# A change to a kernel

A Trainium2 kernel in raw Bass. Each change is traced through the code before it is run; then its result is given, and at the end why.

## The kernel

This version passes the check below. Parts that the changes do not touch are left out, as marked.

~~~python
from contextlib import ExitStack
import concourse.bass as bass
from concourse import mybir
ALU = mybir.AluOpType
ACT = mybir.ActivationFunctionType
F32 = mybir.dt.float32
F32R = mybir.dt.float32r
BF16 = mybir.dt.bfloat16
F16 = mybir.dt.float16
I32 = mybir.dt.int32
U32 = mybir.dt.uint32
X = mybir.AxisListType.X
RMAX = bass.bass_isa.ReduceOp.max
P = 128
KIB = 1024
# ... lines 16 to 18 left out
def build(nc, ins, out):
    x_d, src_d, dst_d = ins["x"], ins["src"], ins["dst"]
    N, D = x_d.shape
    E = src_d.shape[0]
    NT = N // P
    KD = D // P
# ... lines 25 to 28 left out
    TOPK = 2
    HEADS, CH1 = ins["L1_gnn_att_src1"].shape
    CH2 = ins["L1_gnn_att_src2"].shape[1]
    F1 = HEADS * CH1
    KF = F1 // P
    EC = 4
    EP = EC * P
    EQ = E // EP
    assert E % EP == 0 and EQ <= P and N == 8 * P
    ctx = ExitStack()
    with ctx:
        used = []
        def sem(name):
            used.append(nc.alloc_semaphore(name))
            return used[-1]
# ... lines 44 to 49 left out
        def place(name, shape, dt, at):
            return nc.alloc_sbuf_tensor_at(name, shape, dt, offset=BASE + at)
# ... lines 52 to 54 left out
        PS = ctx.enter_context(nc.psum_tensor("PS", [P, 8, 512], F32))
        x = place("x_res", [P, NT, D], F32, 0)
        xln = place("xln", [P, NT, D], F32, 16 * KIB)
        xT = place("xT", [P, KD, N], F32, 32 * KIB)
# ... lines 59 to 61 left out
        ident = place("ident", [P, P], F32, 98 * KIB)
        onesb = place("onesb", [P, P], BF16, 98 * KIB + 512)
        before = place("before", [P, P], BF16, 98 * KIB + 768)
# ... lines 65 to 84 left out
        def bcast(v, n):
            return v.rearrange("(o n) -> o n", o=1).to_broadcast([P, n])
        def within(value, least, most):
            return nc.s_assert_within(value, least, most,
                                      skip_runtime_bounds_check_because="it follows from the loop's bounds")
# ... lines 90 to 96 stand in the diff
            with nc.Block() as block:
                @block.vector
                def _(dve):
                    n = [0]
                    def link(ins):
                        n[0] += 1
                        ins.then_inc(s_chain, 1)
                        dve.wait_ge(s_chain, n[0])
                    if loaded is not None:
                        dve.wait_ge(loaded, 16)
                    for t in range(NT):
                        last = dve.bn_stats(st[:, t, :], src[:, t, :])
                    link(last)
                    for t in range(NT):
                        last = dve.bn_aggr(mv[:, t, :], st[:, t, :])
# ... lines 112 to 119 left out
                    for t in range(NT):
                        dve.tensor_scalar(xln[:, t, :], src[:, t, :], mv[:, t, 0:1], rs[:, t:t + 1],
# ... lines 122 to 127 stand in the diff
                        act.wait_ge(s_turned, t + 1)
                        act.copy(xT[:, :, t * P:(t + 1) * P],
# ... lines 130 to 135 stand in the diff
                            pe.wait_ge(s_moved, t - 1)
                        for k in range(KD):
                            last = pe.transpose(PS[:, t % 2, k * P:(k + 1) * P], xln[:, t, k * P:(k + 1) * P],
                                                ident[:])
                        last.then_inc(s_turned, 1)
# ... lines 141 to 162 left out
        rows = place("rows", [1, 6, NT], F32, 206 * KIB + 256)
# ... lines 164 to 168 left out
        def by_tile(a, t):
            return a[:, :, t * P:(t + 1) * P]
# ... lines 171 to 176 left out
        s_chain, s_chp = sem("prep_chain"), sem("prep_chain_pool")
        s_stat, s_sqrt, s_rs, s_norm = (sem("ln0_" + k) for k in ("stat", "sqrt", "rs", "norm"))
        s_xt, s_xtm, s_h0, s_hi0, s_lo0 = (sem("h0_" + k) for k in ("turned", "moved", "sum", "hi", "lo"))
# ... lines 180 to 182 left out
            def _(sp):
                sp.dma_start(dstq[:], dst_d.rearrange("(q e) -> q e", e=EP)).then_inc(s_in_e, 16)
                sp.dma_start(srcq[:], src_d.rearrange("(q e) -> q e", e=EP)).then_inc(s_in_e, 16)
                sp.dma_start(x[:], x_d.rearrange("(t p) d -> p t d", p=P)).then_inc(s_in_x, 16)
                sp.dma_start(W0[:], ins["L0_gnn_W"].rearrange("(k p) n -> p k n", p=P)).then_inc(s_in_w, 16)
                sp.dma_start(b0[:], bcast(ins["L0_gnn_b"], D)).then_inc(s_in_w, 16)
                sp.dma_start(wdiff[:], bcast(ins["L0_gnn_diffusion_weights"], STEPS + 1)).then_inc(s_in_w, 16)
# ... lines 190 to 426 left out
        lo = [place("lo0", [P, NT, D], F32R, 128 * KIB), place("lo1", [P, NT, D], F32R, 32 * KIB)]
        acc = place("acc", [P, NT, D], F32, 176 * KIB)
        least1 = place("least1", [P, 2, N], F32, 192 * KIB)
        cur = place("cur", [P, 2, D], F32, 202 * KIB)
        phase()
# ... lines 432 to 440 stand in the diff
                    pool.tensor_scalar(least1[:, s % 2, :], CT[:, s, :], 1.0, None, ALU.max).then_inc(s_one, 1)
                    pool.tensor_scalar(CT[:, s, :], CT[:, s, :], 0.0, NEG, ALU.is_equal, ALU.mult
                                       ).then_inc(s_none, 1)
            @block.tensor
            def _(pe):
                for i in range(1, STEPS + 1):
# ... lines 447 to 449 left out
                    for t in range(NT):
# ... lines 451 to 459 left out
                        mm.then_inc(s_sum, 1)
            @block.scalar
            def _(act):
                for i in range(1, STEPS + 1):
                    for t in range(NT):
                        n = (i - 1) * NT + t
                        act.wait_ge(s_sum, n + 1)
# ... lines 467 to 513 left out
        def routing(name, X0, K, logits_w, bias_d, b2_d, flat, NB, xs, xln, xT, sb, prefetch, vectors=None):
            s_w, s_log, s_logm, s_exp, s_pick = (sem(f"{name}_{k}") for k in ("w", "logits", "moved", "exp", "pick"))
            s_rank, s_pos, s_jt, s_sc, s_behind = (sem(f"{name}_{k}") for k in ("rank", "pos", "jtab", "scattered", "behind"))
            s_chain, s_lead, s_gate = sem(name + "_chain"), sem(name + "_lead"), sem(name + "_gate")
# ... lines 518 to 521 left out
            sw, swT, cnt, nb, cum, beg = sb["sw"], sb["swT"], sb["cnt"], sb["nb"], sb["cum"], sb["beg"]
            first, more, off, offo, nbi = sb["first"], sb["more"], sb["off"], sb["offo"], sb["nbi"]
            G, MG, pos, posi = sb["G"], sb["MG"], sb["pos"], sb["posi"]
            jtab, c0, c1, own, owni, start, starti = (
                sb[k] for k in ("jtab", "c0", "c1", "own", "owni", "start", "starti"))
# ... lines 527 to 549 stand in the diff
                            pool.indirect_dma_start(xs, bass.IndirectOffsetOnAxis(posi[:, t, k:k + 1], 0),
                                                    xln[:, t, :], None).then_inc(s_sc, 16)
                    pool.wait_ge(s_sc, 16 * NT * K)
                @block.tensor
                def _(pe):
                    pe.wait_ge(s_w, 48)
                    for t in range(NT):
                        if t >= 2:
                            pe.wait_ge(s_logm, t - 1)
                        for k in range(KD):
                            mm = pe.matmul(PS[:, t % 2, 0:X0], xT[:, k, t * P:(t + 1) * P], wg[:, k, :],
# ... lines 561 to 568 stand in the diff
                        for j in range(min(t, NT)):
# ... lines 570 to 580 left out
                def _(act):
                    if K == 1:
                        act.wait_ge(s_lead, 1)
                        act.activation(sb["gate"][:], sm[:], ACT.Exp).then_inc(s_gate, 1)
                    for t in range(NT if K > 1 else 0):
                        act.wait_ge(s_ready, t + 1)
# ... lines 587 to 593 stand in the diff
                def _(dve):
                    n = [0]
                    def link(ins):
                        n[0] += 1
                        ins.then_inc(s_chain, 1)
                        dve.wait_ge(s_chain, n[0])
                    dve.wait_ge(s_w, 48)
# ... lines 601 to 634 left out
                    def summed(dst, src):
                        link(dve.tensor_tensor_scan(dst[:], src[:], src[:], 0.0, ALU.add, ALU.bypass))
# ... lines 637 to 675 left out
                        link(dve.tensor_copy(sb["rowsi"][:], beg[:]))
# ... lines 677 to 701 left out
        def router_buffers(tag, X0, K, NB, flat, at, scratch=None):
            NO = NB if flat else NB - X0
# ... lines 704 to 715 left out
            for group in (names, passing):
                if group is passing:
                    made["end"] = at
                    at = at if scratch is None else scratch[0]
                for k, (shape, dt) in group.items():
                    if k == "c0" and scratch is not None:
                        at = scratch[1]
# ... lines 723 to 732 left out
        r0 = router_buffers("r0", NX0, TOPK, NB0, False, 176 * KIB, (102 * KIB, 199 * KIB + 512))
        assert r0["end"] <= 199 * KIB + 512, r0["end"] / 1024
        WR = 8
        w1r = place("w1r", [P, WR, KD, H], F32, 112 * KIB)
        w2r = place("w2r", [P, WR, HC, D], F32, 144 * KIB)
        s_w0, s_w1 = ([lasting(f"x{n}_w{j}") for j in range(WR)] for n in (0, 1))
# ... lines 739 to 840 stand in the diff
        xgT = place("xgT", [P, 2, KD, P], F32, 42 * KIB)
        hT = place("hT", [P, 2, HC, P], F32, 110 * KIB)
        yo = place("yo", [P, 4, D], F32, 199 * KIB + 512)
# ... lines 844 to 853 left out
        def loop(eng, body):
            for j in range(WR):
                body(j, 0, j, False)
            with eng.Fori(1, NX0 // WR - 1) as g:
                for j in range(WR):
# ... lines 859 to 871 stand in the diff
                return slice(e, e + 1) if isinstance(e, int) else bass.ds(e, 1)
            with nc.Block() as block:
                @block.gpsimd
                def _(pool):
# ... lines 876 to 878 left out
                    LAG = 6
                    def fetch(e):
                        wait(pool, s_t, e - 3)
                        pool.indirect_dma_start(xg[:, e % 4, :], None, xs[0:rows, :], bass.IndirectOffsetOnAxis(
                            picked[:, e:e + 1], 0), bounds_check=rows - 1, oob_is_err=False).then_inc(s_xg[e % 4], 16)
                    def store(e):
                        pool.wait_ge(s_ym, e + 1)
                        pool.indirect_dma_start(ys[0:rows, :], bass.IndirectOffsetOnAxis(picked[:, e:e + 1], 0),
                                                yo[:, e % 4, :], None, bounds_check=rows - 1, oob_is_err=False
                                                ).then_inc(s_ys[e % 4], 16)
                    pool.wait_ge(s_clear, 1)
                    for e in range(blocks + LAG):
                        if e < blocks:
# ... lines 892 to 902 stand in the diff
                            sp.dma_start(xg[:, j % 4, :], xs[bass.ds(first_row(sp, table, e, rows), P), :]
                                         ).then_inc(s_xg[j % 4], 16)
                        ahead = e + WR // 2
                        if not isinstance(e, int):
                            ahead = within(sp.snap(ahead), 0, blocks - 1)
# ... lines 908 to 916 left out
                def _(pe):
                    pe.wait_ge(s_b1, 16)
# ... lines 919 to 921 left out
                    mm.then_inc(s_b1t, 1)
                    def turn(e, g, j):
                        pe.wait_ge(s_xg[j % 4], (g * (WR // 4) + j // 4 + 1) * 16)
# ... lines 925 to 954 left out
                def _(act):
# ... lines 956 to 977 left out
                    if picked is None:
                        store(blocks - 1, (blocks - 1) % 4)
                        act.wait_ge(s_ys[0], 16 * (blocks + 1))
                @block.vector
                def _(dve):
                    def turned(e, j):
                        dve.wait_ge(s_t, e + 1)
                        wait(dve, s_h, e - 1)
                        dve.tensor_copy(xgT[:, j % 2, :, :].rearrange("p k n -> p (k n)"), PS[:, j % 2, :]
                                        ).then_inc(s_tm, 1)
# ... lines 988 to 995 left out
                    def body(e, g, j, last):
                        if not last:
                            turned(e + 1, (j + 1) % 4)
                        if not (isinstance(e, int) and e == 0):
                            moved(e - 1, g * (WR // 4) + (j - 1) // 4, (j + 3) % 4)
                    loop(dve, body)
# ... lines 1002 to 1008 stand in the diff
        s_t, s_tm, s_h, s_hm, s_y, s_ym = (sem("x1_" + k) for k in ("t", "tm", "h", "hm", "y", "ym"))
        with nc.Block() as block:
# ... lines 1011 to 1017 left out
            def _(sp):
                def body(j):
# ... lines 1020 to 1022 left out
                    sp.dma_start(w1r[:, 0, :, :], ins["L0_ffn_W1"][bass.ds(e, 1)].rearrange(
                        "o (k p) h -> p (o k) h", p=P)).then_inc(s_w, 16)
                    sp.dma_start(w2r[:, 0, :, :], ins["L0_ffn_W2"][bass.ds(e, 1)].rearrange(
                        "o (k p) h -> p (o k) h", p=P)).then_inc(s_w, 16)
# ... lines 1027 to 1053 left out
            def _(act):
                def body(j):
                    e = act.value_load(owni[0:1, bass.ds(j, 1)], min_val=0, max_val=NX0 - 1)
                    act.wait_ge(s_h, j + 1)
                    for c in range(HC):
                        a = act.activation(hT[:, 0, c, :], PS[:, 2, c * P:(c + 1) * P], ACT.Relu,
                                           bias=b1T[:, c, bass.ds(e, 1)])
                    a.then_inc(s_hm, 1)
                each(act, body)
            @block.vector
            def _(dve):
                def body(j):
                    dve.wait_ge(s_t, j + 1)
                    dve.tensor_copy(xgT[:, 0, :, :].rearrange("p k n -> p (k n)"), PS[:, 0, :]).then_inc(s_tm, 1)
                    dve.wait_ge(s_y, j + 1)
                    dve.tensor_copy(yo[:, 0, :], PS[:, 4, :]).then_inc(s_ym, 1)
                each(dve, body)
# ... lines 1071 to 1077 stand in the diff
        W1t = [place("W1t0", [P, KD, FH1], F32, 161 * KIB), place("W1t1", [P, KD, FH1 // 2], F32, 169 * KIB),
               place("W1t2", [P, KD, FH1 // 2], F32, r0["M_at"])]
# ... lines 1080 to 1084 left out
        nmr2 = place("nmr2", [P, NT], F32, 97 * KIB + 448)
        st2 = place("st2", [P, NT, 6], F32, 97 * KIB + 480)
# ... lines 1087 to 1093 stand in the diff
        with nc.Block() as block:
# ... lines 1095 to 1101 stand in the diff
                sp.dma_start(W1t[2][:], W_d[:, :, FH1 + FH1 // 2:F1]).then_inc(s_w1t, 16)
            @block.gpsimd
            def _(pool):
                def gather(t):
                    if t >= 4:
                        pool.wait_ge(s_sum, t - 3)
# ... lines 1108 to 1138 stand in the diff
                        mm = pe.matmul(PS[:, 7, t * 2 * HEADS:(t + 1) * 2 * HEADS], xT[:, k, own], v1[:, k, :],
                                       start=(k == 0), stop=(k == KD - 1))
# ... lines 1141 to 1158 left out
            def _(act):
                def h_moved(t):
                    act.wait_ge(s_h, t + 1)
                    act.copy(h1[:, t, 0:HEADS // 2, 0:CH1],
                             PS[:, 4 + t % 2, :].rearrange("p (h c) -> p h c", c=CH1)).then_inc(s_hm, 1)
                    act.wait_ge(s_hq, t + 1)
                    q = slice(t % 2 * FH1 // 2, (t % 2 + 1) * FH1 // 2)
                    act.copy(h1[:, t, HEADS // 2:HEADS // 2 + 2, 0:CH1],
                             PS[:, 6, q].rearrange("p (h c) -> p h c", c=CH1)).then_inc(s_hqm, 1)
                def root(t):
# ... lines 1169 to 1187 stand in the diff
                def link(ins):
                    n[0] += 1
                    ins.then_inc(s_chain, 1)
                    dve.wait_ge(s_chain, n[0])
# ... lines 1192 to 1195 left out
                    link(dve.reciprocal(u, s))
                    link(dve.tensor_scalar(u, u, v, s, ALU.mult, ALU.add))
# ... lines 1198 to 1204 stand in the diff
                    dve.scalar_tensor_tensor(o, yb[:, t % 4, 1, :], top[:, t, 1:2], o, ALU.mult, ALU.add
                                             ).then_inc(s_sum, 1)
                    dve.wait_ge(s_sum, t + 1)
                    link(dve.bn_stats(st[:, t, :], o))
                    link(dve.bn_aggr(mv[:, t, :], st[:, t, :]))
                    dve.tensor_scalar(one(ve, t), mv[:, t, 1:2], LN_EPS, None, ALU.add).then_inc(s_stat, 1)
# ... lines 1211 to 1223 stand in the diff
                    dve.tensor_scalar(one(ve2, t), mv2[:, t, 1:2], LN_EPS, None, ALU.add).then_inc(s_stat2, 1)
                def scaled(t):
                    dve.wait_ge(s_sqrt2, t + 1)
                    rooted(one(ve2, t), one(sq2, t), one(tq2, t))
                    link(dve.tensor_scalar(one(tq2, t), one(tq2, t), 0.5, None, ALU.mult))
                    link(dve.reciprocal(one(rs2, t), one(tq2, t)))
                    dve.scalar_tensor_tensor(one(nmr2, t), mv2[:, t, 0:1], -1.0, one(rs2, t), ALU.mult, ALU.mult
# ... lines 1231 to 1242 stand in the diff
        as02 = place("as02", [P, NT, HEADS], F32, 97 * KIB + 256)
# ... lines 1244 to 1265 left out
        def attend(tag, KI, CH, xT, W, W_d, v, h, bias_d, adr, qdr, final):
            F = HEADS * CH
# ... lines 1268 to 1277 left out
            if final:
                UNITS = [[(t, 0, slice(0, FH), slice(0, FH))] for t in range(NT)] + quarters
                H0 = 6
                H_AT = (0, 1), (0, 3), (1, 1), (1, 5), (2, 1), (2, 5), (3, 5), (4, 1), (4, 5), (5, 1)
            else:
# ... lines 1283 to 1291 stand in the diff
                    if hd < HEADS - 2:
# ... lines 1293 to 1297 left out
            EARLY = 5
# ... lines 1299 to 1313 stand in the diff
                bias = place(tag + "_bias", [P, F], F32, 16 * KIB)
# ... lines 1315 to 1318 left out
            s_w = [sem(f"{tag}_w{j}") for j in range(2)]
# ... lines 1320 to 1327 left out
            s_bias, s_relu, s_sum, s_all, s_exp, s_O, s_ev, s_tr, s_xm, s_chain = (
                sem(f"{tag}_{k}") for k in ("bias", "relu", "sum", "scores", "exp", "O", "ev", "tr", "xm", "chain"))
            s_oT, s_z, s_ze, s_ln = (sem(f"{tag}_{k}") for k in ("oT", "z", "ze", "ln"))
            with nc.Block() as block:
                @block.sync
                def _(sp):
                    for half in range(2 if final else 0):
                        sp.dma_start(W[half][:], W_d.rearrange(
                            "(k p) n -> p k n", p=P)[:, :, half * FH:(half + 1) * FH]).then_inc(s_w[half], 16)
                    if not final:
                        with nc.allow_non_contiguous_dma(reason="one value per head and partition"):
                            sp.dma_start(b1T2[:], bias_d.rearrange("(h c) -> c h", c=CH)).then_inc(s_bias, 16)
# ... lines 1340 to 1475 left out
                def _(dve):
# ... lines 1477 to 1526 left out
                        maxed(1, t)
# ... lines 1528 to 1534 stand in the diff
                    normed(HEADS - 1)
                    if final:
                        dve.wait_ge(s_ev, HEADS * EVS)
                        dve.wait_ge(s_bias, 16)
# ... lines 1539 to 1547 left out
                        for t in range(NT):
                            last = dve.scalar_tensor_tensor(x[:, t, :], zo[:, t, :], ve[:, t:t + 1], x[:, t, :],
# ... lines 1550 to 1552 left out
                def _(pe):
# ... lines 1554 to 1613 left out
                    def rows(hd, moved):
# ... lines 1615 to 1621 left out
                    def turned(hd, half, moved):
                        pe.wait_ge(s_ev, EVS * (hd + 1))
                        wait(pe, s_xm, 2 * hd + half)
                        pe.wait_ge(s_hm, moved)
                        for d in range(NT // 2):
                            mm = pe.transpose(PS[:, 3, d * P:(d + 1) * P], o1[:, half * NT // 2 + d, :], ident[:])
                        mm.then_inc(s_tr, 1)
                    def q_row(hd):
                        pe.wait_ge(s_q, hd + 1)
                        pe.wait_ge(s_bm, 1)
                        for t in range(NT):
                            mm = pe.matmul(PS[:, 2 + t // 4, (t % 4) * P:(t % 4 + 1) * P],
                                           q4[:, hd % 2, t:t + 1].to_broadcast([P, P]), ident[:], start=True, stop=True)
                        mm.then_inc(s_q0, 1)
                    a_row(0)
                    if final:
                        pe.wait_ge(s_w[0], 16)
                    for i in range(H0):
# ... lines 1640 to 1647 stand in the diff
                    pe.wait_ge(s_q0m, 1)
                    pe.wait_ge(s_ones, 1)
                    turns = 0
                    for k in range(PAIRS):
# ... lines 1652 to 1655 left out
                        if (hd, s) in H_AFTER:
                            wait(pe, s_hm, H_AFTER[hd, s])
# ... lines 1658 to 1695 left out
        s_zb, s_bias, s_sum, s_add, s_out = [sem(f"f_zb{t}") for t in range(NT)], sem("f_bias"), sem("f_sum"), sem("f_add"), sem("f_out")
        with nc.Block() as block:
            @block.sync
            def _(sp):
                for t in range(NT):
                    sp.wait_ge(s_add, t + 1)
                    sp.dma_start(out[t * P:(t + 1) * P, :], x[:, t, :]).then_inc(s_out, 16)
                sp.wait_ge(s_out, 16 * NT)
            @block.gpsimd
            def _(pool):
                for t in range(NT):
                    pool.indirect_dma_start(zb[:, t, :], None, ys_dram[1][0:N, :],
                                            bass.IndirectOffsetOnAxis(r1["posi"][:, t, 0:1], 0)).then_inc(s_zb[t], 16)
            @block.tensor
            def _(pe):
                for t in range(NT):
                    pe.matmul(PS[:, t, :], r1["swT"][:, t * P:(t + 1) * P], r1["b2s"][:], start=True, stop=True
                              ).then_inc(s_bias, 1)
            @block.vector
            def _(dve):
                for t in range(NT):
                    dve.wait_ge(s_zb[t], 16)
                    dve.wait_ge(s_bias, t + 1)
                    dve.tensor_tensor(zb[:, t, :], zb[:, t, :], PS[:, t, :], ALU.add).then_inc(s_sum, 1)
                    dve.wait_ge(s_sum, t + 1)
                    dve.scalar_tensor_tensor(x[:, t, :], zb[:, t, :], r1["gate"][:, t:t + 1], x[:, t, :],
                                             ALU.mult, ALU.add).then_inc(s_add, 1)
# ... lines 1723 to 1740 left out
~~~

## The check

Each version is built for the chip and then run in the instruction-level simulator with its race detector on. The run must end, and the outputs must be finite and agree with the reference within bounds. A version can fail by a data race, a semaphore race, a deadlock, NaN or inf, wrong values, a read of memory that it has not written, or a refusal by the build. The simulator fills memory that was never written with NaN and refuses most reads of bytes that still belong to an earlier tile.

## Change 1, to the kernel above

~~~diff
--- before.py
+++ after.py
@@ -90,7 +90,7 @@
         def phase():
             if len(used) > 70:
                 recycle()
-        def layernorm(name, src, xln, xT, loaded=None):
+        def layernorm(name, src, xln, xT, loaded=None, vectors=None):
             s_stat, s_sqrt, s_tiles = sem(name + "_stat"), sem(name + "_sqrt"), sem(name + "_tiles")
             s_turned, s_moved = sem(name + "_turned"), sem(name + "_moved")
             s_chain = sem(name + "_chain")
@@ -122,6 +122,9 @@
                                           ALU.subtract, ALU.mult).then_inc(s_tiles, 1)
                 @block.scalar
                 def _(act):
+                    if vectors is not None:
+                        vectors.move_att(act)
+                        vectors.move(act, 0, 5)
                     act.wait_ge(s_stat, 1)
                     act.activation(sq[:], ve[:], ACT.Sqrt).then_inc(s_sqrt, 1)
                     for t in range(NT):
@@ -130,6 +133,9 @@
                                  PS[:, t % 2, :].rearrange("p (k n) -> p k n", k=KD)).then_inc(s_moved, 1)
                 @block.tensor
                 def _(pe):
+                    if vectors is not None:
+                        vectors.turn_att(pe)
+                        vectors.products(pe, 0, 5)
                     for t in range(NT):
                         pe.wait_ge(s_tiles, t + 1)
                         if t >= 2:
@@ -432,9 +438,101 @@
         s_sum, s_cur, s_hi, s_lo, s_acc = (sem("gnn_" + k) for k in ("sum", "cur", "hi", "lo", "acc"))
         s_chain = sem("gnn_chain")
         s_one, s_ln, s_none, s_log = (sem("gnn_" + k) for k in ("one", "ln", "none", "log"))
+        v1 = place("v1", [P, KD, 2 * HEADS], F32, 96 * KIB)
+        v2 = place("v2", [P, KF, 2 * HEADS], F32, 96 * KIB + 256)
+        class Vectors:
+            chunks = ([("L1_gnn_W1", k, c) for k in range(KD) for c in range(F1 // 512)] +
+                      [("L1_gnn_W2", k, 0) for k in range(KF)])
+            wc = place("wc", [P, len(chunks), 512], F32, 112 * KIB)
+            wct = place("wct", [P, 2, 512], F32, 172 * KIB)
+            att1 = place("att1", [2 * HEADS, CH1], F32, 96 * KIB + 768)
+            att2 = place("att2", [HEADS, 2 * CH2], F32, 97 * KIB + 256)
+            att1T = place("att1T", [P, 2 * HEADS], F32, 97 * KIB + 768)
+            att2T = place("att2T", [P, HEADS // 2, 4], F32, 97 * KIB + 832)
+            assert CH1 == P and 2 * CH2 == P and HEADS * CH2 == 512
+            def __init__(self):
+                self.s_att, self.s_attp, self.s_attm, self.s_zero = (
+                    sem("v_att"), sem("v_turned_att"), sem("v_moved_att"), sem("v_zero"))
+                self.s_wc, self.s_wt, self.s_wtm, self.s_v = (
+                    [sem(f"v_w{j}") for j in range(4)], sem("v_turned"), sem("v_moved"), sem("v_sum"))
+            def load(self, sp):
+                att1, att2 = self.att1, self.att2
+                sp.dma_start(att1[0:HEADS, :], ins["L1_gnn_att_src1"]).then_inc(self.s_att, 16)
+                sp.dma_start(att1[HEADS:2 * HEADS, :], ins["L1_gnn_att_dst1"]).then_inc(self.s_att, 16)
+                sp.dma_start(att2[0:HEADS // 2, :], ins["L1_gnn_att_src2"].rearrange("(b h) c -> b (h c)", h=2)
+                             ).then_inc(self.s_att, 16)
+                sp.dma_start(att2[HEADS // 2:HEADS, :], ins["L1_gnn_att_dst2"].rearrange("(b h) c -> b (h c)", h=2)
+                             ).then_inc(self.s_att, 16)
+                n = len(self.chunks) // 4
+                for j, w in enumerate(("L1_gnn_W1", "L1_gnn_W1", "L1_gnn_W2", "L1_gnn_W2")):
+                    half = ins[w].rearrange("(g k p) n -> g p k n", g=2, p=P)[j % 2]
+                    sp.dma_start(self.wc[:, n * j:n * (j + 1), :].rearrange(
+                        "p (k c) n -> p k (c n)", c=half.shape[2] // 512), half).then_inc(self.s_wc[j], 16)
+            def clear(self, pool):
+                pool.memset(self.att2T[:], 0.0).then_inc(self.s_zero, 1)
+            def turn_att(self, pe):
+                pe.wait_ge(self.s_att, 64)
+                pe.transpose(PS[:, 4, 0:2 * HEADS], self.att1[:], ident[0:2 * HEADS, 0:2 * HEADS])
+                pe.transpose(PS[:, 4, 2 * HEADS:3 * HEADS], self.att2[:], ident[0:HEADS, 0:HEADS]
+                             ).then_inc(self.s_attp, 1)
+            def turned(self, pe, i):
+                pe.wait_ge(self.s_wc[i // (len(self.chunks) // 4)], 16)
+                if i >= 2:
+                    pe.wait_ge(self.s_wtm, i - 1)
+                for b in range(4):
+                    mm = pe.transpose(PS[:, 5 + i % 2, b * P:(b + 1) * P], self.wc[:, i, b * P:(b + 1) * P], ident[:])
+                mm.then_inc(self.s_wt, 1)
+            def summed(self, pe, i):
+                name, k, c = self.chunks[i]
+                pe.wait_ge(self.s_wtm, i + 1)
+                for b in range(4):
+                    if name == "L1_gnn_W1":
+                        hd = 4 * c + b
+                        to = PS[:, 7, k * 2 * HEADS + hd:(k + 1) * 2 * HEADS:HEADS]
+                        by = self.att1T[:, hd:2 * HEADS:HEADS]
+                    else:
+                        at = (KD + k) * 2 * HEADS
+                        to = PS[:, 7, at:at + 2 * HEADS].rearrange("p (a h) -> p a h", a=2)[:, :, 2 * b:2 * b + 2]
+                        by = self.att2T[:, b, :]
+                    mm = pe.matmul(to, self.wct[:, i % 2, b * P:(b + 1) * P], by, start=True, stop=True)
+                mm.then_inc(self.s_v, 1)
+            def products(self, pe, first, last):
+                self.turned(pe, first)
+                pe.wait_ge(self.s_attm, 1)
+                for i in range(first, last):
+                    if i + 1 < last:
+                        self.turned(pe, i + 1)
+                    self.summed(pe, i)
+            def move_att(self, act):
+                act.wait_ge(self.s_attp, 1)
+                act.wait_ge(self.s_zero, 1)
+                act.copy(self.att1T[:], PS[:, 4, 0:2 * HEADS])
+                for a in range(2):
+                    for half in range(2):
+                        own = slice(half * CH2, (half + 1) * CH2)
+                        last = act.copy(self.att2T[own, :, 2 * a + half], PS[own, 4, 2 * HEADS + a * HEADS // 2:
+                                                                              2 * HEADS + (a + 1) * HEADS // 2])
+                last.then_inc(self.s_attm, 1)
+            def move(self, act, first, last):
+                for i in range(first, last):
+                    act.wait_ge(self.s_wt, i + 1)
+                    if i >= 2:
+                        act.wait_ge(self.s_v, i - 1)
+                    act.copy(self.wct[:, i % 2, :], PS[:, 5 + i % 2, :]).then_inc(self.s_wtm, 1)
+                if last < len(self.chunks):
+                    return
+                act.wait_ge(self.s_v, len(self.chunks))
+                act.copy(v1[:].rearrange("p k n -> p (k n)"), PS[:, 7, 0:KD * 2 * HEADS])
+                act.copy(v2[:].rearrange("p k n -> p (k n)"), PS[:, 7, KD * 2 * HEADS:(KD + KF) * 2 * HEADS])
+        vectors = Vectors()
         with nc.Block() as block:
+            @block.sync
+            def _(sp):
+                sp.wait_ge(s_sum, 2 * NT)
+                vectors.load(sp)
             @block.gpsimd
             def _(pool):
+                vectors.clear(pool)
                 for s in range(NT):
                     if s >= 2:
                         pool.wait_ge(s_log, s - 1)
@@ -527,23 +625,19 @@
             b2s = sb["b2s"]
             NO = NB if flat else NB - X0
             LOGP = P.bit_length() - 1
-            V_AHEAD = 5
+            V_FIRST, V_AHEAD = 5, 7
             with nc.Block() as block:
                 @block.sync
                 def _(sp):
                     sp.dma_start(wg[:], logits_w.rearrange("(k p) n -> p k n", p=P)).then_inc(s_w, 16)
                     sp.dma_start(bg[:], bcast(bias_d, X0)).then_inc(s_w, 16)
                     sp.dma_start(b2s[:], b2_d).then_inc(s_w, 16)
-                    if vectors is not None:
-                        vectors.load(sp)
+                    sp.dma_start(xs[N * K:N * K + P, :], xln[:, 0, :]).then_inc(s_behind, 16)
                     prefetch(sp)
-                    sp.dma_start(xs[N * K:N * K + P, :], xln[:, 0, :]).then_inc(s_behind, 16)
                     sp.wait_ge(s_behind, 16)
                 @block.gpsimd
                 def _(pool):
                     pool.iota(jtab[:], [[1, NO], [0, X0]], 0, 0, allow_small_or_imprecise_dtypes=True).then_inc(s_jt, 1)
-                    if vectors is not None:
-                        vectors.clear(pool)
                     pool.wait_ge(s_pos, 1)
                     for t in range(NT):
                         for k in range(K):
@@ -561,8 +655,7 @@
                                            start=(k == 0), stop=(k == KD - 1))
                         mm.then_inc(s_log, 1)
                     if vectors is not None:
-                        vectors.turn_att(pe)
-                        vectors.products(pe, 0, V_AHEAD)
+                        vectors.products(pe, V_FIRST, V_AHEAD)
                     pe.wait_ge(s_pick, 1)
                     for t in range(NT + 1):
                         o = PS[:, 2 + t // 8, (t % 8) * X0:(t % 8 + 1) * X0]
@@ -587,7 +680,7 @@
                         act.activation(lg[:, t, :], lg[:, t, :], ACT.Exp, bias=nm[:, t:t + 1],
                                        accum_out=sm[:, t:t + 1]).then_inc(s_exp, 1)
                     if vectors is not None:
-                        vectors.move(act)
+                        vectors.move(act, V_FIRST, len(vectors.chunks))
                     act.wait_ge(s_tw, 1)
                     act.copy(swT[:], PS[0:X0, 0:2, :].rearrange("p a n -> p (a n)")).then_inc(s_twm, 1)
                 @block.vector
@@ -739,102 +832,21 @@
         def load_weights(sp, W1_d, W2_d, one, j, s_w):
             sp.dma_start(w1r[:, j, :, :], W1_d[one].rearrange("o (k p) h -> p (o k) h", p=P)).then_inc(s_w[j], 16)
             sp.dma_start(w2r[:, j, :, :], W2_d[one].rearrange("o (k p) h -> p (o k) h", p=P)).then_inc(s_w[j], 16)
-        v1 = place("v1", [P, KD, 2 * HEADS], F32, 96 * KIB)
-        v2 = place("v2", [P, KF, 2 * HEADS], F32, 96 * KIB + 256)
-        class Vectors:
-            chunks = ([("L1_gnn_W1", k, c) for k in range(KD) for c in range(F1 // 512)] +
-                      [("L1_gnn_W2", k, 0) for k in range(KF)])
-            wc = place("wc", [P, len(chunks), 512], F32, 112 * KIB)
-            wct = place("wct", [P, 2, 512], F32, 32 * KIB)
-            att1 = place("att1", [2 * HEADS, CH1], F32, 96 * KIB + 768)
-            att2 = place("att2", [HEADS, 2 * CH2], F32, 97 * KIB + 256)
-            att1T = place("att1T", [P, 2 * HEADS], F32, 97 * KIB + 768)
-            att2T = place("att2T", [P, HEADS // 2, 4], F32, 97 * KIB + 832)
-            assert CH1 == P and 2 * CH2 == P and HEADS * CH2 == 512
-            def __init__(self):
-                self.s_att, self.s_attp, self.s_attm, self.s_zero = (
-                    sem("v_att"), sem("v_turned_att"), sem("v_moved_att"), sem("v_zero"))
-                self.s_wc, self.s_wt, self.s_wtm, self.s_v = (
-                    [sem(f"v_w{j}") for j in range(4)], sem("v_turned"), sem("v_moved"), sem("v_sum"))
-            def load(self, sp):
-                att1, att2 = self.att1, self.att2
-                sp.dma_start(att1[0:HEADS, :], ins["L1_gnn_att_src1"]).then_inc(self.s_att, 16)
-                sp.dma_start(att1[HEADS:2 * HEADS, :], ins["L1_gnn_att_dst1"]).then_inc(self.s_att, 16)
-                sp.dma_start(att2[0:HEADS // 2, :], ins["L1_gnn_att_src2"].rearrange("(b h) c -> b (h c)", h=2)
-                             ).then_inc(self.s_att, 16)
-                sp.dma_start(att2[HEADS // 2:HEADS, :], ins["L1_gnn_att_dst2"].rearrange("(b h) c -> b (h c)", h=2)
-                             ).then_inc(self.s_att, 16)
-                n = len(self.chunks) // 4
-                for j, w in enumerate(("L1_gnn_W1", "L1_gnn_W1", "L1_gnn_W2", "L1_gnn_W2")):
-                    half = ins[w].rearrange("(g k p) n -> g p k n", g=2, p=P)[j % 2]
-                    sp.dma_start(self.wc[:, n * j:n * (j + 1), :].rearrange(
-                        "p (k c) n -> p k (c n)", c=half.shape[2] // 512), half).then_inc(self.s_wc[j], 16)
-            def clear(self, pool):
-                pool.memset(self.att2T[:], 0.0).then_inc(self.s_zero, 1)
-            def turn_att(self, pe):
-                pe.wait_ge(self.s_att, 64)
-                pe.transpose(PS[:, 4, 0:2 * HEADS], self.att1[:], ident[0:2 * HEADS, 0:2 * HEADS])
-                pe.transpose(PS[:, 4, 2 * HEADS:3 * HEADS], self.att2[:], ident[0:HEADS, 0:HEADS]
-                             ).then_inc(self.s_attp, 1)
-            def turned(self, pe, i):
-                pe.wait_ge(self.s_wc[i // (len(self.chunks) // 4)], 16)
-                if i >= 2:
-                    pe.wait_ge(self.s_wtm, i - 1)
-                for b in range(4):
-                    mm = pe.transpose(PS[:, 5 + i % 2, b * P:(b + 1) * P], self.wc[:, i, b * P:(b + 1) * P], ident[:])
-                mm.then_inc(self.s_wt, 1)
-            def summed(self, pe, i):
-                name, k, c = self.chunks[i]
-                pe.wait_ge(self.s_wtm, i + 1)
-                for b in range(4):
-                    if name == "L1_gnn_W1":
-                        hd = 4 * c + b
-                        to = PS[:, 7, k * 2 * HEADS + hd:(k + 1) * 2 * HEADS:HEADS]
-                        by = self.att1T[:, hd:2 * HEADS:HEADS]
-                    else:
-                        at = (KD + k) * 2 * HEADS
-                        to = PS[:, 7, at:at + 2 * HEADS].rearrange("p (a h) -> p a h", a=2)[:, :, 2 * b:2 * b + 2]
-                        by = self.att2T[:, b, :]
-                    mm = pe.matmul(to, self.wct[:, i % 2, b * P:(b + 1) * P], by, start=True, stop=True)
-                mm.then_inc(self.s_v, 1)
-            def products(self, pe, first, last):
-                if first == 0:
-                    self.turned(pe, 0)
-                    pe.wait_ge(self.s_attm, 1)
-                for i in range(first, last):
-                    if i + 1 < len(self.chunks):
-                        self.turned(pe, i + 1)
-                    self.summed(pe, i)
-            def move(self, act):
-                act.wait_ge(self.s_attp, 1)
-                act.wait_ge(self.s_zero, 1)
-                act.copy(self.att1T[:], PS[:, 4, 0:2 * HEADS])
-                for a in range(2):
-                    for half in range(2):
-                        own = slice(half * CH2, (half + 1) * CH2)
-                        last = act.copy(self.att2T[own, :, 2 * a + half], PS[own, 4, 2 * HEADS + a * HEADS // 2:
-                                                                              2 * HEADS + (a + 1) * HEADS // 2])
-                last.then_inc(self.s_attm, 1)
-                for i in range(len(self.chunks)):
-                    act.wait_ge(self.s_wt, i + 1)
-                    if i >= 2:
-                        act.wait_ge(self.s_v, i - 1)
-                    act.copy(self.wct[:, i % 2, :], PS[:, 5 + i % 2, :]).then_inc(self.s_wtm, 1)
-                act.wait_ge(self.s_v, len(self.chunks))
-                act.copy(v1[:].rearrange("p k n -> p (k n)"), PS[:, 7, 0:KD * 2 * HEADS])
-                act.copy(v2[:].rearrange("p k n -> p (k n)"), PS[:, 7, KD * 2 * HEADS:(KD + KF) * 2 * HEADS])
         def first_experts(sp):
-            for e in range(WR):
+            def second(e):
                 sp.dma_start(w2r[:, e, :, :], ins["L0_ffn_W2"][e:e + 1].rearrange("o (k p) h -> p (o k) h", p=P)
                              ).then_inc(s_w0[e], 16)
+            for e in range(WR - 1):
+                second(e)
             for e in range(WR):
                 sp.wait_ge(vectors.s_wt, 2 * e + 2)
                 sp.dma_start(w1r[:, e, :, :], ins["L0_ffn_W1"][e:e + 1].rearrange("o (k p) h -> p (o k) h", p=P)
                              ).then_inc(s_w0[e], 16)
+            sp.wait_ge(vectors.s_v, len(vectors.chunks))
+            second(WR - 1)
         phase()
-        layernorm("ln1", x, xln, xT)
+        layernorm("ln1", x, xln, xT, None, vectors)
         phase()
-        vectors = Vectors()
         routing("rt0", NX0, TOPK, ins["L0_ffn_Wg"], ins["L0_ffn_bg"], ins["L0_ffn_b2"], False, NB0,
                 xs_dram[0], xln, xT, r0, first_experts, vectors)
         xg = place("xg", [P, 4, D], F32, 102 * KIB)
@@ -859,13 +871,15 @@
                     body(eng.snap(g * WR + j), g, j, False)
             for j in range(WR):
                 body(NX0 - WR + j, NX0 // WR - 1, j, j == WR - 1)
-        def experts(tag, blocks, table, W1_d, W2_d, b1_d, xs, ys, rows, loop, s_w, fetched, owner=None, picked=None):
+        beta = place("beta", [P, D], F32, 32 * KIB)
+        def experts(tag, blocks, table, W1_d, W2_d, b1_d, xs, ys, rows, loop, s_w, fetched, owner=None, picked=None,
+                    beta_d=None):
             NX = b1_d.shape[0]
             s_clear = sem(tag + "_clear")
             s_xg = [sem(f"{tag}_xg{j}") for j in range(4)]
             s_ys = [sem(f"{tag}_ys{j}") for j in range(1 if picked is None else 4)]
             s_t, s_tm, s_h, s_hm, s_y, s_ym = (sem(tag + "_" + k) for k in ("t", "tm", "h", "hm", "y", "ym"))
-            s_b1, s_b1t, s_b1m = (sem(tag + "_" + k) for k in ("b1", "b1t", "b1m"))
+            s_b1, s_b1t, s_b1m, s_beta = (sem(tag + "_" + k) for k in ("b1", "b1t", "b1m", "beta"))
             def expert(eng, e):
                 if owner is not None:
                     return bass.ds(first_row(eng, owner, e, NX - 1), 1)
@@ -892,11 +906,17 @@
                             fetch(e)
                         if e >= LAG:
                             store(e - LAG)
+                        if beta_d is not None and 2 * LAG <= e < 2 * LAG + NT:
+                            t = e - 2 * LAG
+                            pool.wait_ge(s_beta, 16)
+                            pool.tensor_tensor(x[:, t, :], x[:, t, :], beta[:], ALU.add)
                     for j in range(4):
                         pool.wait_ge(s_ys[j], 16 * (blocks // 4))
                 @block.sync
                 def _(sp):
                     sp.dma_start(b1s[0:NX, :], b1_d).then_inc(s_b1, 16)
+                    if beta_d is not None:
+                        sp.dma_start(beta[:], bcast(beta_d, D)).then_inc(s_beta, 16)
                     def body(e, g, j, last):
                         wait(sp, s_y, e - 3)
                         if picked is None:
@@ -1002,7 +1022,7 @@
                     moved(blocks - 1, (blocks - 1) // 4, (blocks - 1) % 4)
         phase()
         experts("x0", NX0, None, ins["L0_ffn_W1"], ins["L0_ffn_W2"], ins["L0_ffn_b1"], xs_dram[0], ys_dram[0],
-                N * TOPK, loop, s_w0, True, None, r0["rowsi"])
+                N * TOPK, loop, s_w0, True, None, r0["rowsi"], ins["L0_ffn_beta"])
         NO0 = NB0 - NX0
         phase()
         s_next, s_w, s_xg, s_ys = (sem("x1_" + k) for k in ("next", "w", "xg", "ys"))
@@ -1071,7 +1091,6 @@
         yb = place("yb", [P, 4, TOPK, D], F32, 145 * KIB)
         o0 = place("o0", [P, 4, D], F32, 102 * KIB)
         gamma = place("gamma", [P, D], F32, 199 * KIB + 512)
-        beta = place("beta", [P, D], F32, 201 * KIB + 512)
         h1 = place("h1", [P, NT, HEADS, CH1 + 1], F32, 112 * KIB)
         ab = place("ab", [P, NT, 2 * HEADS], F32, 96 * KIB + 768)
         FH1 = F1 // 2
@@ -1087,7 +1106,7 @@
         assert 97 * KIB + 480 + 4 * NT * 6 <= 98 * KIB
         phase()
         s_yb, s_gb, s_w1t = [sem(f"c0_yb{j}") for j in range(4)], sem("c0_gb"), sem("c0_w")
-        s_bias, s_o, s_sum, s_beta, s_chain = (sem("c0_" + k) for k in ("bias", "o", "sum", "beta", "chain"))
+        s_bias, s_o, s_sum, s_chain = (sem("c0_" + k) for k in ("bias", "o", "sum", "chain"))
         s_stat, s_sqrt, s_stat2, s_sqrt2, s_rs2 = (sem("c0_" + k) for k in ("stat", "sqrt", "stat2", "sqrt2", "rs2"))
         s_free, s_xln, s_xt, s_xtm = (sem("c0_" + k) for k in ("free", "xln", "turned", "moved"))
         s_ab, s_h, s_hq, s_hm, s_hqm = (sem("c0_" + k) for k in ("ab", "h", "hq", "hm", "hqm"))
@@ -1095,7 +1114,6 @@
             @block.sync
             def _(sp):
                 sp.dma_start(gamma[:], bcast(ins["L0_ffn_gamma"], D)).then_inc(s_gb, 16)
-                sp.dma_start(beta[:], bcast(ins["L0_ffn_beta"], D)).then_inc(s_gb, 16)
                 W_d = ins["L1_gnn_W1"].rearrange("(k p) n -> p k n", p=P)
                 sp.dma_start(W1t[0][:], W_d[:, :, 0:FH1]).then_inc(s_w1t, 16)
                 sp.dma_start(W1t[1][:], W_d[:, :, FH1:FH1 + FH1 // 2]).then_inc(s_w1t, 16)
@@ -1108,31 +1126,26 @@
                     for k in range(TOPK):
                         pool.indirect_dma_start(yb[:, t % 4, k, :], None, ys_dram[0][0:N * TOPK, :], bass.IndirectOffsetOnAxis(
                             r0["posi"][:, t, k:k + 1], 0)).then_inc(s_yb[t % 4], 16)
-                for t in range(4):
+                for t in range(NT):
                     gather(t)
-                pool.wait_ge(s_gb, 32)
-                for t in range(NT):
-                    pool.tensor_tensor(x[:, t, :], x[:, t, :], beta[:], ALU.add).then_inc(s_beta, 1)
-                    if t + 4 < NT:
-                        gather(t + 4)
             @block.tensor
             def _(pe):
                 def bias(t):
-                    if t >= 2:
-                        pe.wait_ge(s_o, t - 1)
-                    pe.matmul(PS[:, t % 2, :], r0["swT"][:, t * P:(t + 1) * P], r0["b2s"][:], start=True,
+                    if t >= 3:
+                        pe.wait_ge(s_o, t - 2)
+                    pe.matmul(PS[:, t % 3, :], r0["swT"][:, t * P:(t + 1) * P], r0["b2s"][:], start=True,
                               stop=True).then_inc(s_bias, 1)
-                bias(0)
-                bias(1)
+                for t in range(3):
+                    bias(t)
                 for t in range(NT):
-                    if t + 2 < NT:
-                        bias(t + 2)
                     pe.wait_ge(s_xln, t + 1)
-                    if t >= 2:
-                        pe.wait_ge(s_xtm, t - 1)
+                    if t:
+                        pe.wait_ge(s_xtm, t)
                     for k in range(KD):
-                        mm = pe.transpose(PS[:, 2 + t % 2, k * P:(k + 1) * P], xln[:, t, k * P:(k + 1) * P], ident[:])
+                        mm = pe.transpose(PS[:, 3, k * P:(k + 1) * P], xln[:, t, k * P:(k + 1) * P], ident[:])
                     mm.then_inc(s_xt, 1)
+                    if t + 3 < NT:
+                        bias(t + 3)
                     pe.wait_ge(s_xtm, t + 1)
                     own = slice(t * P, (t + 1) * P)
                     for k in range(KD):
@@ -1169,19 +1182,18 @@
                     act.wait_ge(s_stat, t + 1)
                     act.activation(sq[:, t:t + 1], ve[:, t:t + 1], ACT.Sqrt).then_inc(s_sqrt, 1)
                 root(0)
-                root(1)
                 for t in range(NT):
                     act.wait_ge(s_stat2, t + 1)
                     act.activation(sq2[:, t:t + 1], ve2[:, t:t + 1], ACT.Sqrt).then_inc(s_sqrt2, 1)
-                    if t + 2 < NT:
-                        root(t + 2)
+                    if t + 1 < NT:
+                        root(t + 1)
                     act.wait_ge(s_rs2, t + 1)
                     act.activation(xln[:, t, :], x[:, t, :], ACT.Identity, bias=nmr2[:, t:t + 1],
                                    scale=rs2[:, t:t + 1]).then_inc(s_xln, 1)
                     if t:
                         h_moved(t - 1)
                     act.wait_ge(s_xt, t + 1)
-                    act.copy(by_tile(xT, t), PS[:, 2 + t % 2, :].rearrange("p (k n) -> p k n", k=KD)).then_inc(s_xtm, 1)
+                    act.copy(by_tile(xT, t), PS[:, 3, :].rearrange("p (k n) -> p k n", k=KD)).then_inc(s_xtm, 1)
             @block.vector
             def _(dve):
                 n = [0]
@@ -1198,7 +1210,7 @@
                 def summed(t):
                     o = o0[:, t % 4, :]
                     dve.wait_ge(s_bias, t + 1)
-                    dve.tensor_tensor(o, PS[:, t % 2, :], xln[:, t, :], ALU.add).then_inc(s_o, 1)
+                    dve.tensor_tensor(o, PS[:, t % 3, :], xln[:, t, :], ALU.add).then_inc(s_o, 1)
                     dve.wait_ge(s_o, t + 1)
                     dve.wait_ge(s_yb[t % 4], 32 * (t // 4 + 1))
                     link(dve.scalar_tensor_tensor(o, yb[:, t % 4, 0, :], top[:, t, 0:1], o, ALU.mult, ALU.add))
@@ -1211,13 +1223,12 @@
                 def added(t):
                     o = o0[:, t % 4, :]
                     if t == 0:
-                        dve.wait_ge(s_gb, 32)
+                        dve.wait_ge(s_gb, 16)
                     link(dve.scalar_tensor_tensor(o, o, mv[:, t, 0:1], gamma[:], ALU.subtract, ALU.mult))
                     dve.wait_ge(s_sqrt, t + 1)
                     rooted(one(ve, t), one(sq, t), one(tq, t))
                     link(dve.tensor_scalar(one(tq, t), one(tq, t), 0.5, None, ALU.mult))
                     link(dve.reciprocal(one(rs, t), one(tq, t)))
-                    dve.wait_ge(s_beta, t + 1)
                     link(dve.scalar_tensor_tensor(x[:, t, :], o, one(rs, t), x[:, t, :], ALU.mult, ALU.add))
                     link(dve.bn_stats(st2[:, t, :], x[:, t, :]))
                     link(dve.bn_aggr(mv2[:, t, :], st2[:, t, :]))
@@ -1231,12 +1242,10 @@
                                              ).then_inc(s_rs2, 1)
                 summed(0)
                 for t in range(NT):
+                    added(t)
                     if t + 1 < NT:
                         summed(t + 1)
-                    if t:
-                        scaled(t - 1)
-                    added(t)
-                scaled(NT - 1)
+                    scaled(t)
                 dve.wait_ge(s_ab, NT)
                 dve.tensor_copy(ab[:].rearrange("p t h -> p (t h)"), PS[:, 7, 0:NT * 2 * HEADS])
         x2T = place("x2T", [P, KF, N], F32, 16 * KIB)
@@ -1283,9 +1292,10 @@
                 UNITS = [[(NT - 1, 0, slice(0, FH), slice(0, FH))], [(NT - 1, 1, slice(0, FQ), slice(0, FQ))],
                          *([(t, 2, slice(0, FQ), out) for t, _, _, out in unit] for unit in quarters[NT // 2:])]
                 H0 = 2
-                H_AT = (0, 1), (0, 4), (1, 4), (2, 4)
+                H_AT = (0, 1), (0, 5), (1, 1), (2, 1)
             H_AFTER = dict(zip(H_AT, range(H0, len(UNITS))))
-            H_MOVED = {(hd + (s + 3) // NT, (s + 3) % NT): i for (hd, s), i in H_AFTER.items()}
+            LATE = 3 if final else 2
+            H_MOVED = {(hd + (s + LATE) // NT, (s + LATE) % NT): i for (hd, s), i in H_AFTER.items()}
             assert H0 + len(H_AT) == len(UNITS)
             def h_units(hd, s):
                 if not final:
@@ -1299,15 +1309,15 @@
             FIRST = {0: ((1, 5),), 1: ((1, 6),), 2: ((1, 7),), 3: ((2, 0), (2, 1)), 4: ((2, 2), (2, 3)),
                      5: ((2, 4), (2, 5)), 6: ((2, 6), (2, 7)), 7: ((3, 0),)}
             LATER = ({0: (1,), 1: (2,), 2: (3,), 3: (4,), 5: (5, 6), 6: (7,)} if final else
-                     {1: (1,), 2: (2,), 3: (3,), 4: (4, 5), 5: (6,), 6: (7,)})
+                     {0: (1,), 2: (2,), 3: (3,), 4: (4, 5), 5: (6,), 6: (7,)})
             def maxima(hd, s):
                 if hd == 0:
                     return FIRST[s]
                 if s == NT - 1:
                     return ((hd + 3, 0),) if hd + 3 < HEADS else ()
                 return tuple((hd + 2, t) for t in LATER.get(s, ())) if hd + 2 < HEADS else ()
-            A_ROW = {1: 2, **{8 * (hd - 3) + 5: hd for hd in range(3, HEADS)}}
-            Q_AFTER = {4: 1, 7: 2, **{NT * (hd - 1): hd for hd in range(3, HEADS)}}
+            A_ROW = {1: 2, **{8 * (hd - 3) + 6: hd for hd in range(3, HEADS)}}
+            Q_AFTER = {4: 1, 7: 2, **{NT * (hd - 1) + 2: hd for hd in range(3, HEADS)}}
             def h_before(hd, s):
                 return H0 + sum(at < (hd, s) for at in H_AFTER)
             if final:
@@ -1528,7 +1538,7 @@
                     for k in range(PAIRS):
                         hd, s = k // NT, k % NT
                         counted(k)
-                        if hd and s == (4 if final else 0):
+                        if hd and s == (4 if final else 1):
                             normed(hd - 1)
                         for ahead, t in maxima(hd, s):
                             maxed(ahead, t)
@@ -1640,8 +1650,8 @@
                         wait(pe, s_hm, i - 1)
                         h_tile(i, i % 2)
                         if i == (H0 - 3 if final else H0 - 1):
+                            q_row(0)
                             a_row(1)
-                            q_row(0)
                     if final:
                         pe.wait_ge(s_w[1], 16)
                     pe.wait_ge(s_hm, H0)
~~~

### Trace

1. The hunks, in order.
- `layernorm` gains `vectors`; ScalarE runs `move_att`, `move(act, 0, 5)`; TensorE runs `turn_att`, `products(pe, 0, 5)`; banks 4 to 7.
- `v1`, `v2`, `Vectors` move ahead of the diffusion block; `wct` goes from 32 to 172 KiB; `products` and `move` take ranges; `load` follows `s_sum >= 2 * NT`; `clear` runs on Pool there.
- `routing`: `V_FIRST, V_AHEAD = 5, 7`; the `xs` DMA precedes `prefetch`.
- `first_experts`: the `w2r[:, 7]` load follows `vectors.s_v`.
- `experts`: `beta` at 32 KiB, `s_beta`, a Pool add into `x`.
- Combine block: `s_beta` removed, bias in `PS[:, t % 3]`, transposes in bank 3, `root`, `added`, `scaled`, `summed` reordered.
- `attend`: `H_AT`, `LATE`, `LATER`, `A_ROW`, `Q_AFTER`, the `normed` slot, `q_row(0)` before `a_row(1)`.

2. Shapes. The PSUM copy rearranged with `k=KD` gives KD·128 = 512, so KD = 4, D = 512. `HEADS * CH2 == 512` with CH2 = 64 gives HEADS = 8, F1 = 1024, KF = 8. `chunks` has 4·2 + 8 = 16 entries, so `wc` covers 112 to 144 KiB and `wct` 172 to 176 KiB.

3. Do the early writes hit live diffusion buffers? `lo0` is 8·512·4 = 16 KiB at 128 KiB, inside `wc`. The load waits for `s_sum >= 16`, so every matmul group of steps 1 and 2 has completed. Whether `lo[0]` is last read in step 1 or 2 or later, what lies at 112 to 128 KiB and 96 to 98 KiB, and the value of STEPS are all left out. `att2T` covers 97 KiB + 832 to + 896, below `ident` at 98 KiB. The printed lines show no clash.

4. Do the `Vectors` semaphores survive `phase()`? `Vectors()` allocates 11 with `sem`, which appends to `used`; `phase()` calls `recycle()` when `len(used) > 70`. Before the change they were allocated after the last `phase()` and spent inside `rt0`. Now they are allocated after the diffusion `phase()` and cross two more calls, before `ln1` and before `rt0`. At the first call the DMA counts on `s_att`, `s_wc` and `s_zero` are not yet waited on. The printed allocations give 6 + 5 in the preparation block, 10 `gnn_`, 11 `v_` and 6 in `ln1`, which is 38. The rest and the body of `recycle` are left out, so the total cannot be formed. This stays open.

5. The `ln1` handshake. TensorE: `turn_att` needs `s_att >= 64` and raises `s_attp`. ScalarE's `move_att` needs `s_attp`, `s_zero` and raises `s_attm`. `turned(0)` gives `s_wt` = 1. For i = 0, `turned(1)` gives 2 and `summed(0)` needs `s_wtm >= 1`. For i = 1, `turned(2)` rewrites bank 5 after `s_wtm >= 1`. For i = 3, `turned(4)` needs `s_wc[1]` and `s_wtm >= 3`. For i = 4 only `summed(4)` runs, needing `s_wtm >= 5`. ScalarE at i = 4 needs `s_wt >= 5`, `s_v >= 3`. All are reachable, the counters end at 5, 5, 5, and neither engine needs VectorE for this part. No cycle forms.

6. The resumption in `rt0`. `products(pe, 5, 7)`: `turned(5)` needs `s_wtm >= 4`, `turned(6)` needs 5, `summed(5)` needs 6, `summed(6)` needs 7. ScalarE reaches `move(act, 5, 16)` after the Exp loop, where `move` stood before. The call that continues from `V_AHEAD` is left out; the new `products` issues `turned(first)` itself, so `products(pe, 7, 16)` brings `s_wt` and `s_v` to 16. Bank 7 results from chunks 0 to 4 must last until the final copies. Each `start=True` clears written-bits and not data, as the Trainium skill's page "PSUM — Partial Sum Buffer" states, and nothing accumulates. The printed `ln1` and `rt0` lines use banks 0 to 3 otherwise, so the data stays.

7. `wct` against `w2r`. `w1r[:, e]` is 4 KiB, the bytes of chunks 2e and 2e + 1, guarded by `s_wt >= 2 * e + 2`; e = 7 needs 16. `w2r[:, 7]` covers 172 to 176 KiB, exactly `wct`, and `sp.wait_ge(vectors.s_v, len(vectors.chunks))` precedes its load. The last ScalarE write to `wct` precedes `summed(15)` through `s_wtm >= 16`. `r0` begins at 176 KiB. The `xs` DMA is still awaited by `s_behind`. Closed by the `s_v` wait.

8. `beta`. It covers 32 to 34 KiB, old `xT` bytes whose readers finished in `rt0`; `xgT` starts at 42 KiB. The DMA writes it under its name and `pool.wait_ge(s_beta, 16)` precedes the read. With LAG = 6, e = 12 to 19 gives t = 0 to 7; `loop` implies NX0 of at least 16, so `blocks + LAG` is at least 22. All operands are SBUF, legal for GpSimd, and each add touches its own tile. The adds carry no increment; the reader `added(t)` sits two blocks later, and the removed `s_beta` wait is replaced by the block boundary, on which the unsignalled `v1`, `v2` copies also depend. `s_gb` now has one DMA, matching 16.

9. Combine block by hand. VectorE: `summed(0)`, then `added(t)`, `summed(t + 1)`, `scaled(t)`. ScalarE: `root(0)`, then `sqrt2(t)`, `root(t + 1)`, the `xln(t)` write. At t = 0, `added(0)` needs `s_sqrt` 1; `sqrt2(0)` needs `s_stat2` 1; `root(1)` needs `summed(1)`, issued before `scaled(0)`; `xln(0)` needs `s_rs2` 1. `summed(3)` needs `bias(3)`, issued in TensorE's t = 0 after `xln(0)`, which is done by then. `bias(3)` reuses bank 0 after `s_o >= 1`; `bias(7)` uses bank 1 after `s_o >= 5`, the read by `summed(4)`. Bank 3 at t = 5 waits for `s_xtm >= 5`. `gather(4)` needs `s_sum >= 1`, `gather(7)` needs 4, and `summed(7)` needs `s_yb[3] >= 64`. `xln(t)` is overwritten after `s_rs2`, which follows `summed(t)`'s read through `s_o`. `o0[:, t % 4]` is rewritten by `summed(t + 4)` after linked reads in `added(t)`. Every wait has an earlier producer.

10. `attend`. Non-final `UNITS` has 2 + 4 entries; H0 + 4 = 6 satisfies the assert. `H_MOVED` becomes (0,3), (0,7), (1,3), (2,3), distinct keys. `A_ROW` keys become 1, 6, 14, 22, 30, 38; `Q_AFTER` 4, 7, 18, 26, 34, 42, 50, each before head hd starts at 8·hd. `LATER` still covers t = 1 to 7. `q_row(0)` waits on `s_q >= 1` and `s_bm >= 1` and writes banks 2 and 3 ahead of `a_row(1)`. The producers, `a_row`, `maxed`, `normed` and the users of `H_MOVED`, `A_ROW` and `Q_AFTER` are left out.

11. Weighing. No printed line yields a certain fault. The open risks are a `recycle()` falling between increments and waits of the `v_` semaphores, then the retimed `attend` tables, then `wc` over `lo0`. The riskiest fully visible access is the load of `w2r[:, 7]` over `wct`, closed by the wait for `s_v >= 16`. The forecast is a pass, with substantial doubt from the omitted lines.

Verdict before the run: it passes the check (chance of passing: 60 in 100).

### Result

The version passed the check.

## Why change 1 passed

A near version read memory that it had not written, or went out of bounds:

~~~text
RuntimeError: Attempt to read data for sbuf tensor v1_4319 (id: 116) accessed memory that's potentially conflicting with
  - v1_2688 (line 51, 
~~~

From that version to this one:

~~~diff
--- before.py
+++ after.py
@@ -872,6 +872,4 @@
             for j in range(WR):
                 body(NX0 - WR + j, NX0 // WR - 1, j, j == WR - 1)
-        v1 = place("v1", [P, KD, 2 * HEADS], F32, 96 * KIB)
-        v2 = place("v2", [P, KF, 2 * HEADS], F32, 96 * KIB + 256)
         beta = place("beta", [P, D], F32, 32 * KIB)
         def experts(tag, blocks, table, W1_d, W2_d, b1_d, xs, ys, rows, loop, s_w, fetched, owner=None, picked=None,
~~~

The most fragile point was the move of `v1` and `v2`. ScalarE fills them once, at the end of `move` in `rt0`: `act.copy(v1[:].rearrange("p k n -> p (k n)"), PS[:, 7, 0:KD * 2 * HEADS])`. The combine block later reads `v1[:, k, :]` in a matmul. The change places `v1 = place("v1", ...)` once, ahead of `class Vectors`, and deletes the old placement, so writer and reader name one tensor.

The near version has a second `place("v1", ...)` and `place("v2", ...)` just before `beta`, at the same offsets. These rebind both names after `routing("rt0", ...)` has been built. The copy therefore wrote the first tensor, and the later read named a new one over the same 256 bytes (4·16·4) at 96 KiB. The message fits: a read of `v1_4319` conflicts with `v1_2688`. It names no instruction; the reader is likely that matmul.

The deciding rule is the simulator's, given in the check and the message: most reads of bytes that still belong to an earlier tensor are refused, this one among them. On a chip both names address the same bytes, so the values would likely be intact (not run). The pass itself settles nothing about the chip.

The trace in hindsight. One detail is false: step 4 lists `s_zero` among the DMA counts, but it is raised by 1 by the Pool `memset` in `clear`; the step's doubt does not depend on this. Steps 5 to 9 carried the forecast by closing the `Vectors` handshake, the `wct` and `w2r[:, 7]` overlap, `beta` and the combine block. No step checked that the writer and reader of `v1` name one tensor, which is where the near version failed; step 8 mentions only the unsignalled copies. Steps 3, 4, 6 and 10 rested on left-out lines. Step 7's 4 KiB per slot was inferred, since `H` and `HC` are not printed, as were step 10's four `quarters` entries. The result settles, for the simulator, the doubts over `recycle()`, `wc` over `lo0` and the `attend` tables.

To carry over. When a change moves a `place(...)` of a tensor that is written in one block and read in a later one, check that a placement of that name stands ahead of the writer and that none is left between writer and reader. A second placement at the same offset makes a new tensor that nothing has written, and the simulator refuses most reads of it until it is written.
